# A change to a kernel

A Trainium2 kernel in raw Bass. Each change is traced through the code before it is run; then its result is given, and at the end why.

## The inputs

From the reference program:

~~~python
kernel_name = 'mk_adj_preln_d1_adj_r2_ff9b28'
_drawn_inputs = setup_inputs
def setup_inputs(seed: int=0):
    np.random.seed(seed)
    _w = jnp.asarray
    def _rec_inputs():
        import jax
        import jax.numpy as jnp
        _gk = jax.random.key(seed)
        x = -0.0005963 + 1.001 * jax.random.normal(jax.random.fold_in(_gk, 1), (2048, 256), jnp.float32)
        _w = (1.0 + jnp.arange(2048, dtype=jnp.float32)) ** (-0.5)
        _w = _w / _w.mean()
        _pij = jnp.clip(0.0078125 * _w[:, None] * _w[None, :], 0.0, 1.0)
        _a = jax.random.uniform(jax.random.fold_in(_gk, 2), (2048, 2048)) < _pij
        _af = _a.astype(jnp.float32)
        adj = _af
        return (x, adj)
    x, adj = _rec_inputs()
    def _L0_gnn_setup():
        import jax, jax.numpy as jnp
        import numpy as np
        N = 3072
        D_IN = 256
        D_OUT = 256
        DENSITY = 0.005
        key = jax.random.key(seed)
        ks = jax.random.split(key, 12)
        x = jax.random.normal(ks[0], (N, D_IN), dtype=jnp.float32)
        adj_a = (jax.random.uniform(ks[1], (N, N)) < DENSITY).astype(jnp.float32)
        adj_b = (jax.random.uniform(ks[2], (N, N)) < DENSITY).astype(jnp.float32)
        W_sa = jax.random.normal(ks[3], (D_IN, D_OUT), dtype=jnp.float32) * (1.414 / np.sqrt(D_IN + D_OUT))
        a_sa = jax.random.normal(ks[4], (1, 2 * D_OUT), dtype=jnp.float32) * (1.414 / np.sqrt(1 + 2 * D_OUT))
        stdv = 1.0 / np.sqrt(D_OUT)
        W_gcnb = jax.random.uniform(ks[5], (D_IN, D_OUT), minval=-stdv, maxval=stdv, dtype=jnp.float32)
        b_gcnb = jax.random.uniform(ks[6], (D_OUT,), minval=-stdv, maxval=stdv, dtype=jnp.float32)
        s = 1.0 / np.sqrt(2 * D_IN)
        Wa = jax.random.uniform(ks[7], (1, 2 * D_IN), minval=-s, maxval=s, dtype=jnp.float32)
        ba = jax.random.uniform(ks[8], (1,), minval=-s, maxval=s, dtype=jnp.float32)
        Wb = jax.random.uniform(ks[9], (1, 2 * D_IN), minval=-s, maxval=s, dtype=jnp.float32)
        bb = jax.random.uniform(ks[10], (1,), minval=-s, maxval=s, dtype=jnp.float32)
        return {'x': x, 'adj_a': adj_a, 'adj_b': adj_b, 'W_sa': W_sa, 'a_sa': a_sa, 'W_gcnb': W_gcnb, 'b_gcnb': b_gcnb, 'Wa': Wa, 'ba': ba, 'Wb': Wb, 'bb': bb}
    _L0_gnn_all = _L0_gnn_setup()
    _L0_gnn_in = {k: v for k, v in _L0_gnn_all.items() if k in ('W_sa', 'a_sa', 'W_gcnb', 'b_gcnb', 'Wa', 'ba', 'Wb', 'bb')}
    del _L0_gnn_all
    return {'x': x, 'adj': adj, 'L0_gnn_W_sa': _L0_gnn_in['W_sa'], 'L0_gnn_a_sa': _L0_gnn_in['a_sa'], 'L0_gnn_W_gcnb': _L0_gnn_in['W_gcnb'], 'L0_gnn_b_gcnb': _L0_gnn_in['b_gcnb'], 'L0_gnn_Wa': _L0_gnn_in['Wa'], 'L0_gnn_ba': _L0_gnn_in['ba'], 'L0_gnn_Wb': _L0_gnn_in['Wb'], 'L0_gnn_bb': _L0_gnn_in['bb']}
def setup_inputs(seed=0):
    import zlib
    import numpy as np
    out = dict(_drawn_inputs(seed))
    spreads = {}
    factors = {'L0_gnn_W_sa': 2.942, 'L0_gnn_a_sa': 8.0, 'L0_gnn_b_gcnb': 23.426, 'L0_gnn_Wa': 4.262}
    for name, (base, spread) in spreads.items():
        noise = np.random.default_rng([zlib.crc32(name.encode()), seed]).standard_normal(out[name].shape)
        drawn = base * np.exp(spread * noise) if base else spread * noise
        out[name] = jnp.asarray(drawn.astype(out[name].dtype))
    for name, factor in factors.items():
        out[name] = (out[name] * factor).astype(out[name].dtype)
    return out
~~~

## The kernel

This version passes the check below.

~~~python
from contextlib import ExitStack
import math
import concourse.bass as bass
from concourse import mybir
F32 = mybir.dt.float32
F16 = mybir.dt.float16
I32 = mybir.dt.int32
ALU = mybir.AluOpType
ACT = mybir.ActivationFunctionType
P = 128
N = 2048
D = 256
NT = N // P
KT = D // P
GT = 4
NG = NT // GT
CW = 256
NCH = N // CW
TPC = CW // P
NP = NT // 2
HALF = NP // 2
RING = 4
LAG = 2
BANK = 512
WB = 3
H0_SCALE = 2.0 ** 11
W_SCALE = 2.0 ** 5
PROD = H0_SCALE * W_SCALE
MV_SCALE = 2.0 ** 4
E_SCALE = 2.0 ** 15
FAR = 60000.0
LN_EPS = 1e-5
SUM_EPS = 1e-5
SLOPE = 0.01
MAGIC = float(0x5f3759df)
SL, SR, UA, UB, CA, CB = range(6)
NX = 6
C_AVEC, C_GATE, C_BAB, C_BIAS = 0, 4, 12, 14
C_WT = C_BIAS + D
C_END = C_WT + KT * D
def build(nc, x, adj_t, weights, consts, out):
    with ExitStack() as ctx:
        def sb(name, shape, dt):
            return ctx.enter_context(nc.sbuf_tensor(name, shape, dt))
        def sem(name):
            return ctx.enter_context(nc.semaphore(name))
        ps = ctx.enter_context(nc.psum_tensor("ps", [P, 8, BANK], F32))
        w_sb = sb("w_sb", [P, KT, 2, D], F32)
        c_sb = sb("c_sb", [P, C_END], F32)
        w_hi = sb("w_hi", [P, KT, 2, D], F16)
        w_lo = sb("w_lo", [P, KT, 2, D], F16)
        wx = sb("wx", [P, KT, NX], F32)
        wx_hi = sb("wx_hi", [P, KT, NX], F16)
        wx_lo = sb("wx_lo", [P, KT, NX], F16)
        ident = sb("ident", [P, P], F32)
        log_e = sb("log_e", [P, 1], F32)
        x_sb = sb("x_sb", [P, NT, D], F32)
        stats = sb("stats", [P, NT, 6], F32)
        mean_var = sb("mean_var", [P, NT, 2], F32)
        var_s = sb("var_s", [P, NT], F32)
        half_bits = sb("half_bits", [P, NT], F32)
        guess = sb("guess", [P, NT], F32)
        shift = sb("shift", [P, NT], F32)
        ratio = sb("ratio", [P, NT], F32)
        newton = sb("newton", [P, NT], F32)
        corr = sb("corr", [P, NT], F32)
        xn = sb("xn", [P, 2, GT, D], F32)
        h0t_hi = sb("h0t_hi", [P, KT, N], F16)
        h0t_lo = sb("h0t_lo", [P, KT, N], F16)
        mv_hi = sb("mv_hi", [P, NT, 2, D + 2], F16)
        mv_lo = sb("mv_lo", [P, NT, 2, D + 2], F16)
        exs = sb("exs", [P, NT, NX], F32)
        factor_r = sb("factor_r", [P, NT], F32)
        factor_l = sb("factor_l", [P, NT], F32)
        scale_a = sb("scale_a", [P, NT], F32)
        scale_b = sb("scale_b", [P, NT], F32)
        columns = sb("columns", [P, NT, 3], F32)
        eps_col = sb("eps_col", [P, NT], F32)
        gate_c = sb("gate_c", [P, NT, 2], F32)
        sl_row = sb("sl_row", [P, N], F32)
        adj16 = sb("adj16", [P, 2, NT, CW], F16)
        far = sb("far", [P, 2, 2 * HALF, CW], F16)
        e_raw = sb("e_raw", [P, RING, 2, CW], F32)
        e_hi = sb("e_hi", [P, NT, CW], F16)
        e_lo = sb("e_lo", [P, NT, CW], F16)
        gate_in = sb("gate_in", [P, 2, TPC, 2], F32)
        gate_t = sb("gate_t", [P, 2, TPC, 2], F32)
        gate_b = sb("gate_b", [P, 2, TPC], F32)
        den = sb("den", [P, 2, TPC], F32)
        rden = sb("rden", [P, 2, TPC], F32)
        weight_a = sb("weight_a", [P, 2, TPC], F32)
        part_b = sb("part_b", [P, TPC, D], F32)
        gated_b = sb("gated_b", [P, 2, TPC, D], F32)
        logit = sb("logit", [P, TPC, D], F32)
        res = sb("res", [P, 2, TPC, D], F32)
        w_landed = sem("w_landed")
        c_landed = sem("c_landed")
        x_landed = [sem(f"x_landed{g}") for g in range(NG)]
        adj_landed = [[sem(f"adj_landed{s}{h}") for h in range(2)] for s in range(2)]
        ident_ready = sem("ident_ready")
        consts_ready = sem("consts_ready")
        wl_product = sem("wl_product")
        wx_scaled = sem("wx_scaled")
        wx_high = sem("wx_high")
        wx_ready = sem("wx_ready")
        w_high = sem("w_high")
        w_ready = sem("w_ready")
        stats_done = sem("stats_done")
        moments_done = sem("moments_done")
        var_scaled = sem("var_scaled")
        bits_halved = sem("bits_halved")
        guess_ready = sem("guess_ready")
        shift_ready = sem("shift_ready")
        newton_step = sem("newton_step")
        corr_ready = sem("corr_ready")
        normed = sem("normed")
        xh_ready = sem("xh_ready")
        turned = sem("turned")
        h0t_high = sem("h0t_high")
        h0t_ready = sem("h0t_ready")
        narrow_product = sem("narrow_product")
        exs_ready = sem("exs_ready")
        factors_done = sem("factors_done")
        scales_ready = sem("scales_ready")
        columns_scaled = sem("columns_scaled")
        columns_high = sem("columns_high")
        narrow_ready = sem("narrow_ready")
        sl_turned = sem("sl_turned")
        sl_ready = sem("sl_ready")
        wide_product = sem("wide_product")
        wide_high = sem("wide_high")
        wide_ready = sem("wide_ready")
        far_ready = sem("far_ready")
        z_done = sem("z_done")
        exp_done = sem("exp_done")
        e_high = sem("e_high")
        e_ready = sem("e_ready")
        pair_used = sem("pair_used")
        b_done = sem("b_done")
        last_tile_done = sem("last_tile_done")
        gate_arg = sem("gate_arg")
        b_read = sem("b_read")
        gate_tanh = sem("gate_tanh")
        gate_b_done = sem("gate_b_done")
        b_gated = sem("b_gated")
        den_done = sem("den_done")
        rden_done = sem("rden_done")
        weight_done = sem("weight_done")
        a_read = sem("a_read")
        tanh_done = sem("tanh_done")
        res_ready = sem("res_ready")
        res_free = [sem(f"res_free{s}") for s in range(2)]
        wt_sb = c_sb[:, C_WT:C_END].rearrange("p (k d) -> p k d", k=KT)
        def t_bank(g, k):
            return ps[:, 2 * (g % 2) + k, :]
        def wide_bank(t):
            return ps[:, 4 + t % WB, :].rearrange("p (m d) -> p m d", m=2)
        narrow_bank = ps[:, 7, 0:8 * NT].rearrange("p (t n) -> p t n", n=8)
        wl_bank = ps[:, 7, 8 * NT:8 * NT + 2 * KT].rearrange("p (k n) -> p k n", k=KT)
        def a_bank(s, q):
            return ps[:, 4 * s + q, 0:D + 1]
        def b_bank(s, q):
            return ps[:, 4 * s + TPC + q, 0:D + 2]
        block = ctx.enter_context(nc.Block())
        @block.sync
        def _(sp):
            for g in range(NG):
                sp.dma_start(x_sb[:, g * GT:(g + 1) * GT, :], x[:, g * GT:(g + 1) * GT, :]).then_inc(x_landed[g], 16)
            with sp.Fori(0, NCH // 2 - 1) as r:
                for s in range(2):
                    c = r * 2 + s
                    sp.wait_ge(res_ready, c + 1)
                    sp.dma_start(out[:, bass.ds(c * TPC, TPC), :], res[:, s, :, :]).then_inc(res_free[s], 16)
            sp.wait_ge(res_ready, NCH - 1)
            sp.dma_start(out[:, NT - 2 * TPC:NT - TPC, :], res[:, 0, :, :]).then_inc(res_free[0], 16)
            for q in range(TPC):
                sp.wait_ge(res_ready, NCH + q)
                sp.dma_start(out[:, NT - TPC + q, :], res[:, 1, q, :]).then_inc(res_free[1], 16)
            for s in range(2):
                sp.wait_ge(res_free[s], 16 + 16 * (NCH // 2 + s * (TPC - 1)))
        @block.gpsimd
        def _(pool):
            def load_adj(s, c):
                for half in range(2):
                    js = slice(half * NT // 2, (half + 1) * NT // 2)
                    pool.dma_start(adj16[:, s, js, :], adj_t[bass.ds(c, 1), :, js, :])\
                        .then_inc(adj_landed[s][half], 16)
            def correct(g):
                ts = slice(g * GT, (g + 1) * GT)
                u, n, y = ratio[:, ts], newton[:, ts], corr[:, ts]
                step = g * 11
                pool.wait_ge(guess_ready, g + 1)
                pool.tensor_tensor(n, guess[:, ts], guess[:, ts], ALU.mult).then_inc(newton_step, 1)
                pool.wait_ge(newton_step, step + 1)
                pool.tensor_tensor(u, n, var_s[:, ts], ALU.mult).then_inc(newton_step, 1)
                pool.wait_ge(newton_step, step + 2)
                pool.tensor_scalar(y, u, -0.5, 1.5, ALU.mult, ALU.add).then_inc(newton_step, 1)
                for i in range(2):
                    step = g * 11 + 3 + 4 * i
                    pool.wait_ge(newton_step, step)
                    pool.tensor_tensor(n, y, y, ALU.mult).then_inc(newton_step, 1)
                    pool.wait_ge(newton_step, step + 1)
                    pool.tensor_tensor(n, n, u, ALU.mult).then_inc(newton_step, 1)
                    pool.wait_ge(newton_step, step + 2)
                    pool.tensor_scalar(n, n, -0.5, 1.5, ALU.mult, ALU.add).then_inc(newton_step, 1)
                    pool.wait_ge(newton_step, step + 3)
                    pool.tensor_tensor(y, y, n, ALU.mult).then_inc(newton_step, 1)
                pool.wait_ge(newton_step, g * 11 + 11)
                pool.tensor_scalar(scale_b[:, ts], y, MV_SCALE / PROD, None, ALU.mult).then_inc(corr_ready, 1)
            pool.memset(ident[:, :], 0.0).then_inc(ident_ready, 1)
            pool.wait_ge(ident_ready, 1)
            pool.affine_select(out=ident[:, :], in_=ident[:, :], compare_op=ALU.not_equal, fill=1.0,
                               base=0, pattern=[[-1, P]], channel_multiplier=1).then_inc(ident_ready, 1)
            pool.wait_ge(c_landed, 16)
            pool.tensor_scalar(wx[:, :, UA:UA + 4], c_sb[:, C_GATE:C_GATE + 4 * KT].rearrange("p (k n) -> p k n", k=KT),
                               W_SCALE, None, ALU.mult).then_inc(wx_scaled, 1)
            pool.wait_ge(wx_scaled, 2)
            pool.tensor_copy(wx_hi[:, :, :], wx[:, :, :]).then_inc(wx_high, 1)
            pool.wait_ge(wx_high, 1)
            pool.tensor_tensor(wx_lo[:, :, :], wx[:, :, :], wx_hi[:, :, :], ALU.subtract).then_inc(wx_ready, 1)
            correct(0)
            correct(1)
            pool.wait_ge(x_landed[NG - 1], 16)
            load_adj(0, 0)
            correct(2)
            load_adj(1, 1)
            correct(3)
            pool.wait_ge(factors_done, NG)
            pool.tensor_scalar(columns[:, :, 0], factor_r[:, :], MV_SCALE, None, ALU.mult)
            pool.tensor_scalar(columns[:, :, 1:3], exs[:, :, UA:UA + 2], MV_SCALE, None, ALU.mult).then_inc(columns_scaled, 1)
            pool.tensor_scalar(eps_col[:, :], factor_l[:, :], SUM_EPS * E_SCALE * MV_SCALE, None, ALU.mult)
            for m in range(2):
                pool.tensor_scalar(gate_c[:, :, m], exs[:, :, CA + m], c_sb[:, C_BAB + m:C_BAB + m + 1], None, ALU.add)
            pool.wait_ge(columns_scaled, 1)
            pool.tensor_copy(mv_hi[:, :, 0, D], columns[:, :, 0])
            pool.tensor_copy(mv_hi[:, :, 1, D:D + 2], columns[:, :, 1:3]).then_inc(columns_high, 1)
            pool.wait_ge(columns_high, 1)
            pool.tensor_tensor(mv_lo[:, :, 0, D], columns[:, :, 0], mv_hi[:, :, 0, D], ALU.subtract)
            pool.tensor_tensor(mv_lo[:, :, 1, D:D + 2], columns[:, :, 1:3], mv_hi[:, :, 1, D:D + 2], ALU.subtract)\
                .then_inc(narrow_ready, 1)
            for g in range(NG):
                pool.wait_ge(normed, (g + 1) * GT)
                xs = x_sb[:, g * GT:(g + 1) * GT, :]
                pool.tensor_scalar(xs, xs, 0.5, None, ALU.add).then_inc(xh_ready, 1)
            with pool.Fori(0, NCH // 2 - 1) as r:
                for s in range(2):
                    c = r * 2 + s
                    pool.wait_ge(b_done, (c + 1) * TPC)
                    pool.wait_ge(far_ready, (c + 1) * 2)
                    load_adj(s, c + 2)
        def dve_far(dve, c, s, half, landed):
            dve.wait_ge(adj_landed[s][half], landed)
            if not isinstance(c, int) or c >= 1:
                dve.wait_ge(z_done, c * NP - NP + (half + 1) * HALF)
            js = slice(half * 2 * HALF, (half + 1) * 2 * HALF)
            dve.tensor_scalar(far[:, half, :, :], adj16[:, s, js, :], -FAR, FAR, ALU.mult, ALU.add)\
                .then_inc(far_ready, 1)
        def dve_z(dve, c, p):
            if not isinstance(c, int) or c * NP + p >= RING:
                dve.wait_ge(e_ready, c * NP + p - RING + 1)
            for u in range(2):
                j = 2 * p + u
                ins = dve.scalar_tensor_tensor(out=e_raw[:, p % RING, u, :], in0=sl_row[:, bass.ds(c * CW, CW)],
                                               scalar=exs[:, j, SR:SR + 1], in1=far[:, p // HALF, j % (2 * HALF), :],
                                               op0=ALU.add, op1=ALU.max)
            ins.then_inc(z_done, 1)
        def act_exp(act, p, n):
            act.wait_ge(z_done, n + 1)
            act.activation(e_raw[:, p % RING, :, :], e_raw[:, p % RING, :, :], ACT.Exp,
                           bias=log_e[:, 0:1], scale=SLOPE - 1.0).then_inc(exp_done, 1)
        def act_high(act, p, n):
            if not isinstance(n, int) or n >= NP:
                act.wait_ge(pair_used, n - NP + 1)
            act.wait_ge(exp_done, n + 1)
            act.activation(e_hi[:, 2 * p:2 * p + 2, :], e_raw[:, p % RING, :, :], ACT.Copy).then_inc(e_high, 1)
        def dve_low(dve, p, n):
            dve.wait_ge(e_high, n + 1)
            dve.tensor_tensor(e_lo[:, 2 * p:2 * p + 2, :], e_raw[:, p % RING, :, :],
                              e_hi[:, 2 * p:2 * p + 2, :], ALU.subtract).then_inc(e_ready, 1)
        def dve_part_b(dve, c, s):
            dve.wait_ge(b_done, c * TPC + TPC)
            bank = ps[:, 4 * s + TPC:4 * s + 2 * TPC, :]
            dve.scalar_tensor_tensor(out=gate_in[:, s, :, :], in0=bank[:, :, D:D + 2], scalar=1.0 / MV_SCALE,
                                     in1=gate_c[:, bass.ds(c * TPC, TPC), :], op0=ALU.mult, op1=ALU.add).then_inc(gate_arg, 1)
            if not isinstance(c, int) or c >= 1:
                dve.wait_ge(b_gated, c * TPC)
            bias = c_sb[:, C_BIAS:C_BIAS + D].rearrange("p (o d) -> p o d", o=1).broadcast_to([P, TPC, D])
            dve.scalar_tensor_tensor(out=part_b[:, :, :], in0=bank[:, :, 0:D], scalar=1.0 / MV_SCALE,
                                     in1=bias, op0=ALU.mult, op1=ALU.add).then_inc(b_read, 1)
        def act_gates(act, c, s):
            act.wait_ge(gate_arg, c + 1)
            act.activation(gate_t[:, s, :, :], gate_in[:, s, :, :], ACT.Tanh, scale=0.5).then_inc(gate_tanh, 1)
        def dve_gate_b(dve, c, s):
            dve.wait_ge(gate_tanh, c + 1)
            dve.tensor_scalar(gate_b[:, s, :], gate_t[:, s, :, 1], 1.0, None, ALU.add).then_inc(gate_b_done, 1)
        def act_gated_b(act, c, s):
            act.wait_ge(b_read, c + 2)
            act.wait_ge(gate_b_done, c + 1)
            for q in range(TPC):
                act.activation(gated_b[:, s, q, :], part_b[:, q, :], ACT.Copy, scale=gate_b[:, s, q:q + 1]).then_inc(b_gated, 1)
        def dve_den(dve, c, s, q, nq, n):
            if nq == TPC:
                dve.wait_ge(pair_used, (c + 1) * NP)
            else:
                dve.wait_ge(last_tile_done, q + 1)
            dve.tensor_tensor(den[:, s, q:q + nq], ps[:, 4 * s + q:4 * s + q + nq, D], eps_col[:, bass.ds(c * TPC + q, nq)],
                              ALU.add).then_inc(den_done, 1)
        def dve_rden(dve, s, q, nq, n):
            dve.wait_ge(den_done, n + 1)
            dve.reciprocal(rden[:, s, q:q + nq], den[:, s, q:q + nq]).then_inc(rden_done, 1)
        def dve_weight_a(dve, c, s, q, nq, n):
            dve.wait_ge(rden_done, n + 1)
            dve.wait_ge(gate_tanh, c + 1)
            dve.scalar_tensor_tensor(out=weight_a[:, s, q:q + nq], in0=gate_t[:, s, q:q + nq, 0], scalar=1.0,
                                     in1=rden[:, s, q:q + nq], op0=ALU.add, op1=ALU.mult).then_inc(weight_done, 1)
        def dve_logit(dve, c, s, q, nq, n):
            dve.wait_ge(weight_done, n + 1)
            for qq in range(q, q + nq):
                dve.wait_ge(b_gated, c * TPC + qq + 1)
                ins = dve.scalar_tensor_tensor(out=logit[:, qq, :], in0=a_bank(s, qq)[:, 0:D], scalar=weight_a[:, s, qq:qq + 1],
                                               in1=gated_b[:, s, qq, :], op0=ALU.mult, op1=ALU.add)
            ins.then_inc(a_read, 1)
        def act_tanh(act, q, nq, n):
            act.wait_ge(a_read, n + 2)
            act.activation(logit[:, q:q + nq, :], logit[:, q:q + nq, :], ACT.Tanh, scale=0.25).then_inc(tanh_done, 1)
        def dve_result(dve, c, s, q, nq, n, stores):
            dve.wait_ge(tanh_done, n + 1)
            dve.wait_ge(res_free[s], 16 * stores + 16)
            dve.scalar_tensor_tensor(out=res[:, s, q:q + nq, :], in0=logit[:, q:q + nq, :], scalar=0.5,
                                     in1=x_sb[:, bass.ds(c * TPC + q, nq), :], op0=ALU.mult, op1=ALU.add).then_inc(res_ready, 1)
        @block.scalar
        def _(act):
            act.dma_start(c_sb[:, :], consts).then_inc(c_landed, 16)
            act.dma_start(w_sb[:, :, :, :], weights).then_inc(w_landed, 16)
            def norm(g):
                act.wait_ge(shift_ready, g + 1)
                if g >= 2:
                    act.wait_ge(turned, g - 1)
                for t in range(g * GT, (g + 1) * GT):
                    act.activation(xn[:, g % 2, t % GT, :], x_sb[:, t, :], ACT.Identity, bias=shift[:, t:t + 1],
                                   scale=guess[:, t:t + 1]).then_inc(normed, 1)
            def relu_high(g):
                act.wait_ge(turned, g + 1)
                for k in range(KT):
                    act.activation(h0t_hi[:, k, g * GT * P:(g + 1) * GT * P], t_bank(g, k), ACT.Relu).then_inc(h0t_high, 1)
            def factors(g):
                ts = slice(g * GT, (g + 1) * GT)
                act.wait_ge(exs_ready, g + 1)
                act.activation(factor_r[:, ts], exs[:, ts, SR], ACT.Exp, scale=-SLOPE)
                act.activation(factor_l[:, ts], exs[:, ts, SL], ACT.Exp, scale=SLOPE).then_inc(factors_done, 1)
            def wide_highs(g, half):
                act.wait_ge(scales_ready, g + 1)
                for t in range(g * GT + 2 * half, g * GT + 2 * half + 2):
                    act.wait_ge(wide_product, t + 1)
                    act.activation(mv_hi[:, t, 0, 0:D], wide_bank(t)[:, 0, :], ACT.Copy, scale=scale_a[:, t:t + 1])
                    act.activation(mv_hi[:, t, 1, 0:D], wide_bank(t)[:, 1, :], ACT.Copy, scale=scale_b[:, t:t + 1])\
                        .then_inc(wide_high, 1)
            def sl_rows(first, last, bank):
                cols = slice(first * CW, (last + 1) * CW)
                act.wait_ge(sl_turned, last + 1)
                act.activation(sl_row[:, cols], bank, ACT.Copy).then_inc(sl_ready, 1)
            def chunk0_w(p):
                act_exp(act, p, p)
                if p:
                    act_high(act, p - 1, p - 1)
            norm(0)
            act.wait_ge(wl_product, 1)
            act.activation(wx[:, :, 0:2], wl_bank, ACT.Copy, scale=W_SCALE).then_inc(wx_scaled, 1)
            act.wait_ge(w_landed, 16)
            for k in range(KT):
                act.activation(w_hi[:, k, :, :], w_sb[:, k, :, :], ACT.Copy, scale=W_SCALE).then_inc(w_high, 1)
            relu_high(0)
            norm(1)
            relu_high(1)
            factors(0)
            norm(2)
            act.wait_ge(consts_ready, 1)
            wide_highs(0, 0)
            factors(1)
            wide_highs(0, 1)
            relu_high(2)
            norm(3)
            wide_highs(1, 0)
            factors(2)
            sl_rows(0, 0, ps[:, 0, 0:CW])
            wide_highs(1, 1)
            chunk0_w(0)
            relu_high(3)
            wide_highs(2, 0)
            chunk0_w(1)
            factors(3)
            wide_highs(2, 1)
            chunk0_w(2)
            wide_highs(3, 0)
            chunk0_w(3)
            sl_rows(1, 1, ps[:, 0, CW:2 * CW])
            for b in range(1, NCH // 2):
                sl_rows(2 * b, 2 * b + 1, ps[:, b, :])
            wide_highs(3, 1)
            for p in range(4, NP):
                chunk0_w(p)
            def step(c, s, whole):
                for p in range(NP):
                    n = c * NP + p
                    act_exp(act, p, n)
                    act_high(act, (p - 1) % NP, n - 1)
                    if p == 1:
                        act_gates(act, c - 1, 1 - s)
                    if p == 4:
                        act_gated_b(act, c - 1, 1 - s)
                    if whole and p == 5:
                        act_tanh(act, 0, TPC, c - 2)
            step(1, 1, False)
            with act.Fori(0, NCH // 2 - 1) as r:
                for s in range(2):
                    step(r * 2 + s + 2, s, True)
            act_high(act, NP - 1, NCH * NP - 1)
            act_tanh(act, 0, TPC, NCH - 2)
            act_gates(act, NCH - 1, 1)
            act_gated_b(act, NCH - 1, 1)
            for q in range(TPC):
                act_tanh(act, q, 1, NCH - 1 + q)
        @block.vector
        def _(dve):
            for s in range(2):
                dve.engine_nop().then_inc(res_free[s], 16)
            dve.memset(log_e[:, :], math.log(E_SCALE)).then_inc(consts_ready, 1)
            def moments(g):
                dve.wait_ge(x_landed[g], 16)
                for t in range(g * GT, (g + 1) * GT):
                    dve.bn_stats(stats[:, t, :], x_sb[:, t, :]).then_inc(stats_done, 1)
                for t in range(g * GT, (g + 1) * GT):
                    dve.wait_ge(stats_done, t + 1)
                    dve.bn_aggr(mean_var[:, t, :], stats[:, t, :]).then_inc(moments_done, 1)
            def guesses(g):
                ts = slice(g * GT, (g + 1) * GT)
                dve.wait_ge(moments_done, (g + 1) * GT)
                dve.tensor_scalar(var_s[:, ts], mean_var[:, ts, 1], LN_EPS, H0_SCALE ** -2, ALU.add, ALU.mult).then_inc(var_scaled, 1)
                dve.wait_ge(var_scaled, g + 1)
                dve.tensor_scalar(half_bits[:, ts].bitcast(I32), var_s[:, ts].bitcast(I32), 1, None,
                                  ALU.logical_shift_right).then_inc(bits_halved, 1)
                dve.wait_ge(bits_halved, g + 1)
                dve.tensor_scalar(guess[:, ts].bitcast(I32), half_bits[:, ts].bitcast(I32), -1.0, MAGIC,
                                  ALU.mult, ALU.add).then_inc(guess_ready, 1)
                dve.wait_ge(guess_ready, g + 1)
                dve.scalar_tensor_tensor(out=shift[:, ts], in0=mean_var[:, ts, 0], scalar=-1.0, in1=guess[:, ts],
                                         op0=ALU.mult, op1=ALU.mult).then_inc(shift_ready, 1)
            def relu_low(g):
                for k in range(KT):
                    cols = slice(g * GT * P, (g + 1) * GT * P)
                    dve.wait_ge(h0t_high, g * KT + k + 1)
                    dve.scalar_tensor_tensor(out=h0t_lo[:, k, cols], in0=t_bank(g, k), scalar=0.0,
                                             in1=h0t_hi[:, k, cols], op0=ALU.max, op1=ALU.subtract).then_inc(h0t_ready, 1)
            def narrow_results(g):
                ts = slice(g * GT, (g + 1) * GT)
                dve.wait_ge(narrow_product, g + 1)
                dve.wait_ge(corr_ready, g + 1)
                cb = corr[:, ts].rearrange("p (t o) -> p t o", o=1).broadcast_to([P, GT, NX])
                dve.scalar_tensor_tensor(out=exs[:, ts, :], in0=narrow_bank[:, ts, 0:NX], scalar=1.0 / PROD, in1=cb,
                                         op0=ALU.mult, op1=ALU.mult).then_inc(exs_ready, 1)
            def row_scales(g):
                ts = slice(g * GT, (g + 1) * GT)
                dve.wait_ge(factors_done, g + 1)
                dve.tensor_tensor(scale_a[:, ts], factor_r[:, ts], scale_b[:, ts], ALU.mult).then_inc(scales_ready, 1)
            def wide_lows(g, half):
                dve.wait_ge(scales_ready, g + 1)
                for t in range(g * GT + 2 * half, g * GT + 2 * half + 2):
                    dve.wait_ge(wide_high, t + 1)
                    dve.scalar_tensor_tensor(out=mv_lo[:, t, 0, 0:D], in0=wide_bank(t)[:, 0, :], scalar=scale_a[:, t:t + 1],
                                             in1=mv_hi[:, t, 0, 0:D], op0=ALU.mult, op1=ALU.subtract)
                    dve.scalar_tensor_tensor(out=mv_lo[:, t, 1, 0:D], in0=wide_bank(t)[:, 1, :], scalar=scale_b[:, t:t + 1],
                                             in1=mv_hi[:, t, 1, 0:D], op0=ALU.mult, op1=ALU.subtract).then_inc(wide_ready, 1)
            def chunk0_w(p):
                if p % HALF == 0:
                    dve_far(dve, 0, 0, p // HALF, 16)
                    dve.wait_ge(far_ready, p // HALF + 1)
                if p == 0:
                    dve.wait_ge(sl_ready, 1)
                dve.wait_ge(exs_ready, 2 * p // GT + 1)
                dve_z(dve, 0, p)
                if p >= LAG:
                    dve_low(dve, p - LAG, p - LAG)
            moments(0)
            guesses(0)
            moments(1)
            guesses(1)
            for k in range(KT):
                dve.wait_ge(w_high, k + 1)
                dve.scalar_tensor_tensor(out=w_lo[:, k, :, :], in0=w_sb[:, k, :, :], scalar=W_SCALE,
                                         in1=w_hi[:, k, :, :], op0=ALU.mult, op1=ALU.subtract).then_inc(w_ready, 1)
            relu_low(0)
            moments(2)
            narrow_results(0)
            guesses(2)
            row_scales(0)
            relu_low(1)
            moments(3)
            guesses(3)
            wide_lows(0, 0)
            narrow_results(1)
            wide_lows(0, 1)
            row_scales(1)
            relu_low(2)
            wide_lows(1, 0)
            narrow_results(2)
            chunk0_w(0)
            wide_lows(1, 1)
            row_scales(2)
            relu_low(3)
            chunk0_w(1)
            wide_lows(2, 0)
            narrow_results(3)
            chunk0_w(2)
            wide_lows(2, 1)
            row_scales(3)
            chunk0_w(3)
            wide_lows(3, 0)
            chunk0_w(4)
            wide_lows(3, 1)
            for p in range(5, NP):
                chunk0_w(p)
            def step(c, s, landed, whole, stores):
                for p in range(NP):
                    if p % HALF == 0:
                        dve_far(dve, c, s, p // HALF, landed)
                        dve.wait_ge(far_ready, c * 2 + p // HALF + 1)
                    dve_z(dve, c, p)
                    dve_low(dve, (p - LAG) % NP, c * NP + p - LAG)
                    if p == 0:
                        dve_part_b(dve, c - 1, 1 - s)
                    if p == 2:
                        dve_gate_b(dve, c - 1, 1 - s)
                    if whole and p == 0:
                        dve_den(dve, c - 2, s, 0, TPC, c - 2)
                    if whole and p == 1:
                        dve_rden(dve, s, 0, TPC, c - 2)
                    if whole and p == 2:
                        dve_weight_a(dve, c - 2, s, 0, TPC, c - 2)
                    if whole and p == 3:
                        dve_logit(dve, c - 2, s, 0, TPC, c - 2)
                    if whole and p == 6:
                        dve_result(dve, c - 2, s, 0, TPC, c - 2, stores)
            dve.wait_ge(wide_ready, NT)
            dve.engine_nop().then_inc(a_read, 1)
            dve.engine_nop().then_inc(b_read, 1)
            dve.wait_ge(sl_ready, 1 + NCH // 2)
            dve.wait_ge(narrow_ready, 1)
            step(1, 1, 16, False, 0)
            dve.wait_ge(xh_ready, NG)
            with dve.Fori(0, NCH // 2 - 1) as r:
                for s in range(2):
                    step(r * 2 + s + 2, s, r * 16 + 32, True, r)
            for p in range(NP - LAG, NP):
                dve_low(dve, p, NCH * NP - NP + p)
            last = NCH - 1
            dve_den(dve, last - 1, 0, 0, TPC, last - 1)
            dve_rden(dve, 0, 0, TPC, last - 1)
            dve_weight_a(dve, last - 1, 0, 0, TPC, last - 1)
            dve_logit(dve, last - 1, 0, 0, TPC, last - 1)
            dve_part_b(dve, last, 1)
            dve_result(dve, last - 1, 0, 0, TPC, last - 1, NCH // 2 - 1)
            dve_gate_b(dve, last, 1)
            for q in range(TPC):
                dve_den(dve, last, 1, q, 1, last + q)
                dve_rden(dve, 1, q, 1, last + q)
                dve_weight_a(dve, last, 1, q, 1, last + q)
                dve_logit(dve, last, 1, q, 1, last + q)
                dve_result(dve, last, 1, q, 1, last + q, NCH // 2 - 1)
        @block.tensor
        def _(pe):
            pe.wait_ge(c_landed, 16)
            for k in range(KT):
                for m in range(KT):
                    ins = pe.matmul(wl_bank[:, k, :], wt_sb[:, m, k * P:(k + 1) * P],
                                    c_sb[:, C_AVEC + 2 * m:C_AVEC + 2 * m + 2], start=(m == 0), stop=(m == KT - 1))
            ins.then_inc(wl_product, 1)
            three = [(k, a, b) for k in range(KT) for a, b in ((0, 0), (0, 1), (1, 0))]
            h0t = (h0t_hi, h0t_lo)
            def turn(g):
                if g >= 2:
                    pe.wait_ge(h0t_ready, (g - 1) * KT)
                for t in range(GT):
                    pe.wait_ge(normed, g * GT + t + 1)
                    for k in range(KT):
                        ins = pe.transpose(t_bank(g, k)[:, t * P:(t + 1) * P], xn[:, g % 2, t, k * P:(k + 1) * P], ident[:, :])
                ins.then_inc(turned, 1)
            def narrow(g):
                pe.wait_ge(h0t_ready, (g + 1) * KT)
                for t in range(g * GT, (g + 1) * GT):
                    for i, (k, a, b) in enumerate(three):
                        ins = pe.matmul(narrow_bank[:, t, 0:NX], h0t[a][:, k, t * P:(t + 1) * P],
                                        (wx_hi, wx_lo)[b][:, k, :], start=(i == 0), stop=(i == len(three) - 1))
                ins.then_inc(narrow_product, 1)
            def sl_rows(c):
                bank = ps[:, c // 2, (c % 2) * CW:(c % 2 + 1) * CW]
                pe.wait_ge(exs_ready, c * TPC // GT + 1)
                pe.wait_ge(h0t_ready, (NG if c else 3) * KT)
                if c == 1:
                    pe.wait_ge(sl_ready, 1)
                for q in range(TPC):
                    ins = pe.transpose(bank[:, q * P:(q + 1) * P], exs[:, c * TPC + q, SL:SL + 1].broadcast_to([P, P]),
                                       ident[:, :])
                ins.then_inc(sl_turned, 1)
            def wide(g, half):
                for t in range(g * GT + 2 * half, g * GT + 2 * half + 2):
                    if t >= WB:
                        pe.wait_ge(wide_ready, t - WB + 1)
                    for i, (k, a, b) in enumerate(three):
                        ins = pe.matmul(wide_bank(t), h0t[a][:, k, t * P:(t + 1) * P],
                                        (w_hi, w_lo)[b][:, k, :, :], start=(i == 0), stop=(i == len(three) - 1))
                    ins.then_inc(wide_product, 1)
            pe.wait_ge(ident_ready, 2)
            turn(0)
            turn(1)
            pe.wait_ge(wx_ready, 1)
            narrow(0)
            pe.wait_ge(w_ready, KT)
            wide(0, 0)
            narrow(1)
            wide(0, 1)
            turn(2)
            wide(1, 0)
            narrow(2)
            sl_rows(0)
            wide(1, 1)
            turn(3)
            wide(2, 0)
            narrow(3)
            wide(2, 1)
            wide(3, 0)
            for c in range(1, NCH):
                sl_rows(c)
            wide(3, 1)
            pe.wait_ge(sl_ready, 1 + NCH // 2)
            pe.wait_ge(narrow_ready, 1)
            def adj_products(c, s, q):
                for j in range(NT):
                    if isinstance(c, int) and c == 0 and q == 0:
                        pe.wait_ge(wide_ready, j + 1)
                    cols = slice(q * P, (q + 1) * P)
                    pe.matmul(b_bank(s, q), adj16[:, s, j, cols], mv_hi[:, j, 1, :], start=(j == 0), stop=False)
                    ins = pe.matmul(b_bank(s, q), adj16[:, s, j, cols], mv_lo[:, j, 1, :], start=False, stop=(j == NT - 1))
                ins.then_inc(b_done, 1)
            def w_products(s, q, j):
                cols = slice(q * P, (q + 1) * P)
                pe.matmul(a_bank(s, q), e_hi[:, j, cols], mv_lo[:, j, 0, 0:D + 1], start=(j == 0), stop=False)
                pe.matmul(a_bank(s, q), e_hi[:, j, cols], mv_hi[:, j, 0, 0:D + 1], start=False, stop=False)
                return pe.matmul(a_bank(s, q), e_lo[:, j, cols], mv_hi[:, j, 0, 0:D + 1], start=False, stop=(j == NT - 1))
            def chunk(c, s, landed):
                if not isinstance(c, int) or c >= 1:
                    pe.wait_ge(b_read, c)
                for half in range(2):
                    pe.wait_ge(adj_landed[s][half], landed)
                for q in range(TPC):
                    adj_products(c, s, q)
                if not isinstance(c, int) or c >= 1:
                    pe.wait_ge(a_read, c)
                if isinstance(c, int) and c == NCH - 1:
                    for q in range(TPC):
                        for j in range(NT):
                            if q == 0 and j % 2 == 0:
                                pe.wait_ge(e_ready, c * NP + j // 2 + 1)
                            ins = w_products(s, q, j)
                        ins.then_inc(last_tile_done, 1)
                    return
                for j in range(NT):
                    if j % 2 == 0:
                        pe.wait_ge(e_ready, c * NP + j // 2 + 1)
                    for q in range(TPC):
                        ins = w_products(s, q, j)
                    if j % 2 == 1:
                        ins.then_inc(pair_used, 1)
            chunk(0, 0, 16)
            with pe.Fori(0, NCH // 2 - 1) as r:
                chunk(r * 2 + 1, 1, r * 16 + 16)
                chunk(r * 2 + 2, 0, r * 16 + 32)
            chunk(NCH - 1, 1, 16 * NCH // 2)
def kernel(x, adj, L0_gnn_W_sa, L0_gnn_a_sa, L0_gnn_W_gcnb, L0_gnn_b_gcnb, L0_gnn_Wa, L0_gnn_ba, L0_gnn_Wb, L0_gnn_bb):
    import numpy as np
    import concourse.bacc as bacc
    from concourse.bass_utils import run_bass_kernel_spmd
    x, adj, w_sa, a_sa, w_g, b_g, w_a, b_a, w_b, b_b = (np.asarray(a) for a in (
        x, adj, L0_gnn_W_sa, L0_gnn_a_sa, L0_gnn_W_gcnb, L0_gnn_b_gcnb, L0_gnn_Wa, L0_gnn_ba, L0_gnn_Wb, L0_gnn_bb))
    weights = np.stack([w_sa, w_g]).reshape(2, KT, P, D).transpose(2, 1, 0, 3)
    wt = w_sa.T.reshape(KT, P, D).transpose(1, 0, 2).reshape(P, KT * D)
    a_vec = a_sa.reshape(2, KT, P).transpose(2, 1, 0).reshape(P, 2 * KT)
    halves = np.stack([w_a.reshape(2, D)[0], w_b.reshape(2, D)[0], w_a.reshape(2, D)[1], w_b.reshape(2, D)[1]])
    gates = halves.reshape(4, KT, P).transpose(2, 1, 0).reshape(P, 4 * KT)
    rows = [np.broadcast_to(v.reshape(1, -1), (P, v.size)) for v in (b_a, b_b, b_g)]
    consts = np.concatenate([a_vec, gates, *rows, wt], axis=1)
    x_l = x.reshape(NT, P, D).transpose(1, 0, 2)
    adj_t = adj.reshape(NCH, CW, NT, P).transpose(0, 3, 2, 1)
    arrays = {"x": x_l, "adj_t": adj_t, "weights": weights, "consts": consts}
    arrays = {f"in_{k}": np.ascontiguousarray(v) for k, v in arrays.items()}
    nc = bacc.Bacc("TRN2", target_bir_lowering=False, num_devices=1)
    args = [nc.dram_tensor(k, v.shape, mybir.dt.from_np(v.dtype), kind="ExternalInput").ap() for k, v in arrays.items()]
    out = nc.dram_tensor("out", (P, NT, D), F32, kind="ExternalOutput").ap()
    build(nc, *args, out)
    got = run_bass_kernel_spmd(nc, [arrays], core_ids=[0])
    return np.asarray(got.results[0]["out"]).transpose(1, 0, 2).reshape(N, D)
~~~

## The check

Each version is built for the chip and then run in the instruction-level simulator with its race detector on. The run must end, and the outputs must be finite and agree with the reference within bounds. A version can fail by a data race, a semaphore race, a deadlock, NaN or inf, wrong values, a read of memory that it has not written, or a refusal by the build. The simulator fills memory that was never written with NaN and refuses most reads of bytes that still belong to an earlier tile. The race detector takes semaphore waits and drains, with what follows from them, as order. Queue order serves between TensorE's matmuls and transposes, except in the row-tile case below; on another engine it does not order a compute instruction's write after an earlier compute instruction's read, whatever the distance. It also counts as data races, when nothing orders them, two engines on one PSUM bank and 32-partition quadrant, reads included; two matmuls from different row tiles of one tiling mode into one bank and quadrant; and two Pool instructions in which different Q7 cores both read or both write the same 16 partitions, the cores being counted from each operand's start partition. A wait on an engine's compute instruction covers its earlier compute instructions. Most reads of SBUF or PSUM bytes last written under another tensor's name are refused, padding included.

## Change 1, to the kernel above

~~~diff
--- before.py
+++ after.py
@@ -113,7 +113,7 @@
         shift_ready = sem("shift_ready")
         newton_step = sem("newton_step")
         corr_ready = sem("corr_ready")
-        normed = sem("normed")
+        normed = [sem(f"normed{k}") for k in range(2)]
         xh_ready = sem("xh_ready")
         turned = sem("turned")
         h0t_high = sem("h0t_high")
@@ -239,7 +239,7 @@
             pool.tensor_tensor(mv_lo[:, :, 1, D:D + 2], columns[:, :, 1:3], mv_hi[:, :, 1, D:D + 2], ALU.subtract)\
                 .then_inc(narrow_ready, 1)
             for g in range(NG):
-                pool.wait_ge(normed, (g + 1) * GT)
+                pool.wait_ge(normed[g % 2], (g // 2 + 1) * GT)
                 xs = x_sb[:, g * GT:(g + 1) * GT, :]
                 pool.tensor_scalar(xs, xs, 0.5, None, ALU.add).then_inc(xh_ready, 1)
             with pool.Fori(0, NCH // 2 - 1) as r:
@@ -338,7 +338,7 @@
                     act.wait_ge(turned, g - 1)
                 for t in range(g * GT, (g + 1) * GT):
                     act.activation(xn[:, g % 2, t % GT, :], x_sb[:, t, :], ACT.Identity, bias=shift[:, t:t + 1],
-                                   scale=guess[:, t:t + 1]).then_inc(normed, 1)
+                                   scale=guess[:, t:t + 1]).then_inc(normed[0], 1)
             def relu_high(g):
                 act.wait_ge(turned, g + 1)
                 for k in range(KT):
@@ -370,7 +370,6 @@
             for k in range(KT):
                 act.activation(w_hi[:, k, :, :], w_sb[:, k, :, :], ACT.Copy, scale=W_SCALE).then_inc(w_high, 1)
             relu_high(0)
-            norm(1)
             relu_high(1)
             factors(0)
             norm(2)
@@ -379,14 +378,13 @@
             factors(1)
             wide_highs(0, 1)
             relu_high(2)
-            norm(3)
             wide_highs(1, 0)
             factors(2)
             sl_rows(0, 0, ps[:, 0, 0:CW])
             wide_highs(1, 1)
-            chunk0_w(0)
             relu_high(3)
             wide_highs(2, 0)
+            chunk0_w(0)
             chunk0_w(1)
             factors(3)
             wide_highs(2, 1)
@@ -445,6 +443,13 @@
                 dve.wait_ge(guess_ready, g + 1)
                 dve.scalar_tensor_tensor(out=shift[:, ts], in0=mean_var[:, ts, 0], scalar=-1.0, in1=guess[:, ts],
                                          op0=ALU.mult, op1=ALU.mult).then_inc(shift_ready, 1)
+            def norm(g):
+                dve.wait_ge(shift_ready, g + 1)
+                if g >= 2:
+                    dve.wait_ge(turned, g - 1)
+                for t in range(g * GT, (g + 1) * GT):
+                    dve.tensor_scalar(xn[:, g % 2, t % GT, :], x_sb[:, t, :], guess[:, t:t + 1], shift[:, t:t + 1],
+                                      ALU.mult, ALU.add).then_inc(normed[1], 1)
             def relu_low(g):
                 for k in range(KT):
                     cols = slice(g * GT * P, (g + 1) * GT * P)
@@ -484,16 +489,17 @@
             guesses(0)
             moments(1)
             guesses(1)
+            norm(1)
             for k in range(KT):
                 dve.wait_ge(w_high, k + 1)
                 dve.scalar_tensor_tensor(out=w_lo[:, k, :, :], in0=w_sb[:, k, :, :], scalar=W_SCALE,
                                          in1=w_hi[:, k, :, :], op0=ALU.mult, op1=ALU.subtract).then_inc(w_ready, 1)
             relu_low(0)
+            relu_low(1)
             moments(2)
             narrow_results(0)
             guesses(2)
             row_scales(0)
-            relu_low(1)
             moments(3)
             guesses(3)
             wide_lows(0, 0)
@@ -501,17 +507,18 @@
             wide_lows(0, 1)
             row_scales(1)
             relu_low(2)
+            norm(3)
             wide_lows(1, 0)
             narrow_results(2)
-            chunk0_w(0)
             wide_lows(1, 1)
             row_scales(2)
             relu_low(3)
+            chunk0_w(0)
+            wide_lows(2, 0)
             chunk0_w(1)
-            wide_lows(2, 0)
             narrow_results(3)
+            wide_lows(2, 1)
             chunk0_w(2)
-            wide_lows(2, 1)
             row_scales(3)
             chunk0_w(3)
             wide_lows(3, 0)
@@ -580,12 +587,14 @@
                 if g >= 2:
                     pe.wait_ge(h0t_ready, (g - 1) * KT)
                 for t in range(GT):
-                    pe.wait_ge(normed, g * GT + t + 1)
+                    pe.wait_ge(normed[g % 2], g // 2 * GT + t + 1)
                     for k in range(KT):
                         ins = pe.transpose(t_bank(g, k)[:, t * P:(t + 1) * P], xn[:, g % 2, t, k * P:(k + 1) * P], ident[:, :])
                 ins.then_inc(turned, 1)
             def narrow(g):
                 pe.wait_ge(h0t_ready, (g + 1) * KT)
+                if g:
+                    pe.wait_ge(exs_ready, g)
                 for t in range(g * GT, (g + 1) * GT):
                     for i, (k, a, b) in enumerate(three):
                         ins = pe.matmul(narrow_bank[:, t, 0:NX], h0t[a][:, k, t * P:(t + 1) * P],
~~~

### Trace

1. Hunks in order.
   - `normed` becomes a list of two semaphores, so there is one more semaphore.
   - Pool's wait ahead of the in-place `x_sb` add becomes `normed[g % 2]` at `(g // 2 + 1) * GT`.
   - ACT `norm` now increments `normed[0]`.
   - ACT loses `norm(1)`, which lets `relu_high(1)` follow `relu_high(0)` directly.
   - ACT loses `norm(3)`, and its `chunk0_w(0)` moves behind `wide_highs(2, 0)`.
   - DVE gains a `norm(g)`: a `tensor_scalar` into `xn`, incrementing `normed[1]`.
   - DVE calls `norm(1)` after `guesses(1)`, and `relu_low(1)` moves ahead of `moments(2)`.
   - DVE calls `norm(3)` after `relu_low(2)`; its `chunk0_w(0)` moves behind `relu_low(3)`, `chunk0_w(1)` behind `wide_lows(2, 0)` and `chunk0_w(2)` behind `wide_lows(2, 1)`.
   - PE `turn` waits on `normed[g % 2]` at `g // 2 * GT + t + 1`; `narrow(g)` for g>=1 also waits `exs_ready >= g` (bank 7).

2. Counts of `normed`. ACT runs `norm(0)` and `norm(2)`, so `normed[0]` goes 1..4, then 5..8. DVE runs `norm(1)` and `norm(3)`, so `normed[1]` goes 1..4, then 5..8. PE waits are: g=0 on [0] for 1..4, g=1 on [1] for 1..4, g=2 on [0] for 5..8, g=3 on [1] for 5..8. Pool waits are 4, 4, 8, 8 on [0],[1],[0],[1]. Every target is reached. Each semaphore has one incrementing engine, so no wait can be met by a different engine's increment. No bare use of `normed` remains.

3. Legality of the new instruction. `dve.tensor_scalar(xn[...], x_sb[...], guess[:, t:t + 1], shift[:, t:t + 1], ALU.mult, ALU.add)` has one tensor input and two `[P, 1]` pointer scalars, all SBUF, all F32, all from partition 0. The Trainium skill's VectorE page requires two pointer scalars to share a dtype, and these do. Its hang rule concerns two SBUF tensor inputs in different quadrants, which does not arise. The value is `x*guess + shift`, what ACT Identity computed with scale and bias; only the roundings differ, so F32 accuracy stays.

4. Are the operands of DVE `norm` ready? `x_sb` group g: DVE passed `wait_ge(x_landed[g], 16)` in `moments(g)` earlier. `guess`: `guesses(g)` waits `guess_ready, g + 1` before `shift`. `shift`: `norm` itself opens with `dve.wait_ge(shift_ready, g + 1)`. The same-engine stale scalar danger is covered by that completion wait.

5. `xn` reuse. `norm(1)` is the first write of slot 1. `norm(3)` rewrites slot 1 after `dve.wait_ge(turned, 2)`; `turned`=2 comes at the end of `turn(1)`, which read slot 1 and had itself waited for `normed[1]`>=4. So both the earlier write and the PE reads are ordered first. Slot 0 keeps ACT on both trips, with `turned >= 1` before `norm(2)`.

6. Pool's in-place `x_sb` add. For odd g the final reader is DVE `norm(g)`, covered by `normed[1]` at 4 or 8; a wait covers DVE's earlier `bn_stats` too. For even g, ACT's `norm` waited on `shift_ready`, after the statistics that read the group. Closed for all four groups.

7. Bank 7. Moving `relu_low(1)` ahead of `narrow_results(0)` means `h0t_ready >= 4` no longer implies that DVE finished reading `narrow_bank`. Can `narrow(1)` write bank 7 during that read? The added `pe.wait_ge(exs_ready, g)` asks for 1, which is incremented by `narrow_results(0)`'s read itself. `narrow(2)` asks 2, `narrow(3)` asks 3, the same way. ACT's earlier read of `wl_bank` precedes `narrow(0)` through `wx_scaled`, then Pool, then `wx_ready`. Closed.

8. Banks 0..3. `turn(2)` rewrites banks 0,1 after `h0t_ready >= 2`, so `relu_low(0)` is done, and that followed `h0t_high` from ACT. `turn(3)` rewrites 2,3 after `h0t_ready >= 4`, after both `relu_low(1)` pieces. With ACT on `relu_high(1)` (banks 2,3), DVE can be on `relu_low(0)` (banks 0,1); different banks. `sl_rows(0)` writes bank 0 after `h0t_ready >= 6`, and later rows after 8. Closed.

9. Banks 4..6: `wide_lows` waits `wide_high`, and PE waits `wide_ready, t - WB + 1`. These do not depend on the moved blocks for safety, only for progress.

10. Progress, start. DVE reaches `norm(1)` with no ACT help; `turned`=2 therefore needs only `norm(0)` on ACT. ACT supplies `w_high` before `relu_high(0)`, so DVE's `w_lo` passes. `relu_high(1)` gets `turned`=2; `relu_low(0)`, `relu_low(1)` pass. `narrow(0)` runs at `h0t_ready`=2, then `narrow_results(0)` gives `exs_ready`=1. ACT `factors(0)` passes, `guesses(2)` frees `norm(2)`, `row_scales(0)` frees `wide_highs(0, 0)`, and `narrow(1)` passes with 4 and 1.

11. Progress, middle. `wide_lows(0, 0)` gives `wide_ready`=2, so t=3 passes at 1. `narrow_results(1)`, `factors(1)`, `wide_highs(0, 1)`, `wide_lows(0, 1)`, `row_scales(1)` follow. `turn(2)` gets `normed[0]`=8, so `relu_high(2)` and `relu_low(2)` pass. `norm(3)` has `shift_ready`=4 and `turned`=3. PE `wide(1, 0)` asks 2 and 3 of 4. `wide_lows(1, 0)` passes, `narrow(2)` has 6 and 2, `narrow_results(2)` gives 3, `factors(2)` passes, `sl_rows(0)` turns and is copied. `wide(1, 1)` asks 4 and 5 of 6. `turn(3)` finds `normed[1]`=8. `relu_high(3)` and `relu_low(3)` pass.

12. Progress, chunk 0. DVE `chunk0_w(0)` needs `sl_ready`=1 (ACT, before `wide_highs(1, 1)`) and the adjacency DMA, which Pool issues between `correct(1)` and `correct(2)`, none of which waits on these steps. ACT does `wide_highs(2, 0)` first, needing `wide_product`=10; PE asked `wide_ready` 6 and 7 of 8. ACT `chunk0_w(0)` then finds `z_done`=1. DVE `wide_lows(2, 0)` and `chunk0_w(1)` pass. `narrow(3)` has 8 and 3; `narrow_results(3)` gives 4; `factors(3)` passes after ACT `chunk0_w(1)`, which raised `e_high` to 1. `wide(2, 1)` asks 8 and 9 of 10, so `wide_highs(2, 1)` and DVE `wide_lows(2, 1)` pass.

13. Progress, tail of the moves. DVE `chunk0_w(2)` does `dve_low(0)` on `e_high`=1, available. ACT `chunk0_w(2)` raises it to 2. `row_scales(3)` has `factors_done`=4. DVE `chunk0_w(3)` needs `e_high`=2. `wide(3, 0)` asks 10 and 11 of 12; `wide_highs(3, 0)` has `scales_ready`=4. ACT `chunk0_w(3)` raises `e_high` to 3, which DVE `chunk0_w(4)` needs; that block also asks `e_ready`>=1 and `exs_ready`>=3. `wide(3, 1)` asks 12 and 13 of 14. DVE `chunk0_w(5)` needs `e_high`=4, from ACT `chunk0_w(4)` after `wide_highs(3, 1)`; DVE has already met that through `chunk0_w(4)` and `wide_lows(3, 1)`. No cycle.

14. Do other moved reads lose cover? `wide_highs` and `row_scales` read `scale_b` after `corr_ready`, waited in `narrow_results(g)`, which still precedes `row_scales(g)` in every group. `factor_r` has `factors_done`. `log_e` is covered by ACT's unmoved `consts_ready` wait, before any `act_exp`. `sl_row` and `exs` reads in `chunk0_w` carry their own waits.

15. Weighing: no fault is found. The riskiest access is `narrow(g)` writing bank 7 beside DVE's read of the previous group, closed by `pe.wait_ge(exs_ready, g)`; next is `norm(3)` on `xn`, closed by `dve.wait_ge(turned, g - 1)`. The forecast is that the version passes.

Verdict before the run: it passes the check (chance of passing: 93 in 100).

### Result

The version passed the check.

## Why change 1 passed

A near version failed with a data race:

~~~text
PsumBankConflict: PSUM bank conflict (core 0): DVE READ(ps) and the earlier PE WRITE(ps) both use PSUM bank 7, partitions 0-31, and nothing orders them: the earlier instruction is PE instruction #67 and engine DVE is only synchronized with PE instructions through #44.
Prior Instruction I-1358 :  PE Matmult out=[dt.float32@ps_set+3624:[[4096, 128], [1, 6]]] in=[dt.float16@wx_lo_set+6:[[12, 128], [1, 6]], dt.float16@h0t_hi_set+2688:[[4096, 128], [1, 128]]] start_tensor_calc=False stop_tensor_calc=False tile_size=(128, 128) tile_position=(0, 0) 
[cut]
~~~

From that version to this one:

~~~diff
--- before.py
+++ after.py
@@ -594,4 +594,6 @@
             def narrow(g):
                 pe.wait_ge(h0t_ready, (g + 1) * KT)
+                if g:
+                    pe.wait_ge(exs_ready, g)
                 for t in range(g * GT, (g + 1) * GT):
                     for i, (k, a, b) in enumerate(three):
~~~

The delicate place is bank 7. `narrow(1)` writes its tiles there while DVE may still read `narrow_bank` in `narrow_results(0)`.

In the passing kernel, DVE ran `narrow_results(0)` before `relu_low(1)`. PE's `pe.wait_ge(h0t_ready, (g + 1) * KT)`, which is 4 for g=1, therefore also covered that read. The change puts `relu_low(1)` ahead of `narrow_results(0)`, so 4 can be reached with the read still pending. `pe.wait_ge(exs_ready, g)` restores the order, because `exs_ready` is incremented by the reading instruction.

The near version differs only by that wait. Its message fits: offset 3624 is 40 past the start of bank 7, so tile 5, in `narrow(1)`. PE's first 44 instructions are 4 products, 16 transposes and 24 `narrow(0)` matmuls, so DVE synchronized through #44 knows only `narrow(0)`. Twelve matmuls of `wide(0, 0)` follow, and #67 is the fifth matmul of tile 5. The message does not name DVE's instruction; it is very likely `narrow_results(0)`.

The deciding rule is the message's bank rule, and the Trainium skill's PSUM page says the same: a TensorE write and a VectorE read must not meet in one bank and quadrant. `narrow_results(1)` and `narrow_results(2)` still precede `relu_low(2)` and `relu_low(3)`, so only g=1 lost its cover.

On a chip. No chip run of this version is shown, and a pass in the simulator leaves that open.

The trace in hindsight. The forecast was right. Step 7 decided it: it saw that moving `relu_low(1)` removed the cover of `h0t_ready >= 4` and closed the risk with `pe.wait_ge(exs_ready, g)`. The semaphore counts of steps 2, 5, 8 and 10 to 13 recount correctly, among them `normed` to 8 on each semaphore, `wide(3, 1)` asking 12 and 13 of 14, and `e_high` 4 for DVE `chunk0_w(5)`. The pass bears out the absence of a cycle in steps 10 to 13 and the accuracy expected in step 3. No step rested on left-out lines.

To carry over. When a block that increments a semaphore is moved ahead of a PSUM read on the same engine, check each wait on that semaphore that had covered the read. Where that cover is lost, the next writer of that bank needs another wait that covers the read, such as one on the read's own increment.
